# A change to a kernel

A Trainium2 kernel in raw Bass. Each change is traced through the code before it is run; then its result is given, and at the end why.

## The inputs

From the reference program:

~~~python
kernel_name = 'mk_xattn_ffn_d2_seqx_r8_12bbb5'
~~~

The reference program's inputs, by name, type and shape:

~~~text
x: float32 [4, 512, 128]
ctx_1024: float32 [4, 32, 128]
L0_xattn_ln_m_g: float32 [128]
L0_xattn_ln_m_b: float32 [128]
L0_xattn_ln_l_g: float32 [128]
L0_xattn_ln_l_b: float32 [128]
L0_xattn_Wq: float32 [128, 1024]
L0_xattn_Wkv: float32 [128, 2048]
L0_xattn_Wout: float32 [1024, 128]
L0_ffn_router_w: float32 [128, 8]
L0_ffn_router_b: float32 [8]
L0_ffn_w1: float32 [8, 128, 1024]
L0_ffn_w2: float32 [8, 512, 128]
L1_xattn_w_q: float32 [128, 128]
L1_xattn_w_kv: float32 [128, 16]
L1_xattn_w_concat: float32 [128, 128]
L1_ffn_Wr: float32 [128, 8]
L1_ffn_Wg: float32 [8, 128, 256]
L1_ffn_Wu: float32 [8, 128, 256]
L1_ffn_Wd: float32 [8, 256, 128]
~~~

## The kernel

This version passes the check below. Parts that the changes do not touch are left out, as marked.

~~~python
from contextlib import ExitStack
import concourse.bass as bass
from concourse import mybir
F32 = mybir.dt.float32
F32R = mybir.dt.float32r
I32 = mybir.dt.int32
U32 = mybir.dt.uint32
ALU = mybir.AluOpType
ACT = mybir.ActivationFunctionType
AX = mybir.AxisListType
P = 128
BANK = 512
EPS = 1e-5
class Steps:
    def __init__(self, sem, names):
        self.sem, self.names = sem, names
    def at(self, run, name):
        return self.sem, run * len(self.names) + self.names.index(name) + 1
def rounds(background, order, steps, lanes):
    for _ in range(steps):
        for job in background[:lanes]:
            try:
                name = next(job)
            except StopIteration:
                background.remove(job)
                continue
            if name is not None:
                order.append(name)
def build(nc, x, ctx, lnm_g, lnm_b, lnl_g, lnl_b, Wq, Wkv, Wout, rw, rb, w1, w2, cq, ckv, cc, Wr, Wg, Wu, Wd, out):
    B, S, D = x.shape
    M = ctx.shape[1]
    INNER = Wq.shape[1]
    DH = 64
    H = INNER // DH
    E = rw.shape[1]
    F_B = w2.shape[1]
    F_D = Wd.shape[1]
    HC = 16
    DC = D // HC
    TPB = S // P
    NT = B * TPB
    KT = S // P
    TOPS_OF = TPB + 1
    PAIRS = H // 2
    N = B * S
    ROW = D + 2
    TILES_B = (N - E) // P + E
    TILES_D = (2 * N - E) // P + E
    KNOWN = [(B - 1, B), (2, 3, B)]
    FIRST = [(0, *(-(-((w + 1) * k * S - E * (P - 1)) // P) - w for k in KNOWN[w][:-1])) for w in range(2)]
    EARLY = [FIRST[0][1], FIRST[1][1]]
    LAG = (1, 2)
    GROUP = 4
    RING = 12
    OTS = GROUP + 2
    ALL = B * PAIRS
    assert D == P and B * M == P and S == BANK and HC * M == BANK
    with ExitStack() as stack:
        def sb(name, *shape, dt=F32):
            return stack.enter_context(nc.sbuf_tensor(name, [P, *shape], dt))
        def sem(name):
            return stack.enter_context(nc.semaphore(name))
        X = sb("X", NT, D)
        NRM = sb("NRM", TPB, ROW)
        WC = sb("WC", 4, D)
        WKREP = WC[:, 3, :]
        CTX, CTXN, CT = (WC[:, i, :] for i in range(3))
        STATS = sb("STATS", B, TPB, 6)
        MV = sb("MV", B, TPB, 2)
        RSTD = sb("RSTD", B, TPB)
        NMR = sb("NMR", B, TPB)
        MINUS_HALF = sb("MINUS_HALF", TPB)
        IDENT = sb("IDENT", P)
        ONES = sb("ONES", P)
        GAINS = sb("GAINS", 4)
        GROWS = WC[0:4, 3, :]
        XT = sb("XT", S)
        CTRAW = sb("CTRAW", P)
        WOUT = sb("WOUT", PAIRS, D)
        KCH = sb("KCH", PAIRS, P, dt=F32R)
        KCF = sb("KCF", PAIRS, P)
        TOPS = sb("TOPS", TPB, 2, 2)
        TOPT = sb("TOPT", P + 16 * TPB)
        MINUS = sb("MINUS", P, dt=F32R)
        with ExitStack() as queries:
            QF = queries.enter_context(nc.sbuf_tensor("QF", [P, GROUP, S], F32))
            TOPROW = queries.enter_context(nc.sbuf_tensor("TOPROW", [P, GROUP, S], F32R))
        BIG = sb("BIG", 3, KT * INNER)
        V = BIG[:, 1:3, :].rearrange("p k (t n) -> p k t n", t=KT)
        VC = sb("VC", B, PAIRS // GROUP, P)
        PT = sb("PT", 4, KT, S)
        PTT = PT[:, :, :, :].rearrange("p a k n -> p (a k n)").rearrange("p (r t h n) -> p r t h n", r=2, t=KT, h=2)
        PTC = sb("PTC", 2, 2, S)
        PSUMS = sb("PSUMS", 2, 2, S)
        ROWS_F = sb("ROWS_F", GROUP + 1, 32)
        REC = sb("REC", S)
        RECS = sb("RECS", S, dt=F32R)
        SPREAD_F = PT[:, 2, 0, :].rearrange("p (a n) -> p a n", a=GROUP)
        MINUS_F = PT[:, 2, 1, 0:P]
        SPREAD = sb("SPREAD", GROUP, P, dt=F32R)
        OT = sb("OT", OTS, S)
        RW = sb("RW", 2, E)
        RB = sb("RB", E)
        RBT = RB[:, :].unsqueeze(1).broadcast_to([P, TPB, E])
        TIE = sb("TIE", TPB, E)
        ROUT = sb("ROUT", 2, 6, TPB, E)
        RSM = sb("RSM", 2, 8, TPB)
        PLACE = sb("PLACE", 2, 3, TPB, E)
        SLOT = sb("SLOT", 2, 2, TPB, dt=I32)
        RUN = sb("RUN", 2, NT + 1, E)
        LOWER = sb("LOWER", P)
        TOKEN = sb("TOKEN", 2 * NT)
        EMPTY = sb("EMPTY", ROW)
        LIST_ROWS = [E * N + TILES_B * P, E * N + TILES_D * P]
        NUMBERS = [sb(f"NUMBERS_{w}", LIST_ROWS[i] // P, dt=I32)[:, :] for i, w in enumerate("bd")]
        LIN = sb("LIN", E * NT)
        INCL = sb("INCL", E, E)
        TAB = sb("TAB", 4, E)
        ROW_OF = sb("ROW_OF", TILES_D, dt=I32)
        DONE = sb("DONE", E)
        NEXT = sb("NEXT", E)
        LINB = sb("LINB", TILES_D)
        W_OF = sb("W_OF", TILES_D, dt=I32)
        KREP = PT[:, 1, 0, 0:P]
        VREP = sb("VREP", B, DC)
        with ExitStack() as first:
            def sb1(name, *shape, dt=F32):
                return first.enter_context(nc.sbuf_tensor(name, [P, *shape], dt))
            WA = sb1("WA", 3, INNER)
            XF = sb1("XF", 2, S)
            QH = sb1("QH", 2, S, dt=F32R)
            KH = sb1("KH", 2, S, dt=F32R)
            KF = sb1("KF", 2, S)
        W2ALL = sb("W2ALL", E * F_B)
        SIL = sb("SIL", 3, BANK)
        XGT = sb("XGT", 3, P)
        XG = sb("XG", RING, ROW)
        PASSED = sb("PASSED", TILES_D, E)
        SHIFT = sb("SHIFT", TILES_D, E)
        HAS = sb("HAS", E, NT)
        TAB8 = sb("TAB8", E, E)
        LINROW = sb("LINROW", 2, TILES_D)
        WS = sb("WS", 4, BANK)
        YS = sb("YS", 8, P)
        CMASK = sb("CMASK", HC)
        CMASK4 = sb("CMASK4", 4)
        CTREP = PT[:, 0, 2, :].rearrange("p (b c k) -> p b c k", b=B, c=4)
        C_BUFS = PTC[:, :, :, :].rearrange("p a b n -> p (a b n)")
        KBD = C_BUFS[:, 0:B * P].rearrange("p (b h k) -> p b h k", b=B, h=4)
        TOPC = C_BUFS[:, BANK:2 * BANK].rearrange("p (t c n) -> p t c n", t=TPB, c=4)
        TOPROWC = C_BUFS[:, 2 * BANK:3 * BANK]
        MINUSC = C_BUFS[:, 3 * BANK:3 * BANK + P]
        VBD = C_BUFS[:, 3 * BANK + P:3 * BANK + P + B * 32].rearrange("p (b n) -> p b n", b=B)
        SUMBD = C_BUFS[:, 3 * BANK + P + B * 32:3 * BANK + P + (B + 1) * 32]
        PSUM = stack.enter_context(nc.psum_tensor("PSUM", [P, 8, BANK], F32))
        W1G, W1U = BIG[:, 0, :], BIG[:, 1, :]
        WGUALL = BIG[:, 0, :]
        WDALL = BIG[:, 1, 0:E * 2 * F_D]
        INTS = [PSUMS[:, 0, i, 0:E * NT].bitcast(I32) for i in range(2)]
        TOKEN_INTS = PSUMS[:, 0, 0, E * NT:E * NT + NT].bitcast(I32)
        NORMS = [BIG[:, 2, i * TPB * ROW:(i + 1) * TPB * ROW] for i in range(2 * B - 1)]
        NORM = [NORMS[b].rearrange("p (t n) -> p t n", t=TPB) for b in range(B)]
        NORM2 = [NORMS[B + b].rearrange("p (t n) -> p t n", t=TPB) for b in range(B - 1)] + [NRM[:, :, :]]
        FEAT = [OT[:, b, :] for b in range(B)]
        QT = [NORMS[b][:, 0:S] for b in range(B)]
        OC = PSUMS[:, :, 0, :]
        def dram(name, rows, width):
            return nc.dram_tensor(name, [rows, width], F32, kind="Internal").ap()
        LIST = [dram("lists_b", E * N + TILES_B * P, ROW), dram("lists_d", E * N + TILES_D * P, ROW)]
        RES = [dram("results_b", N + LIST_ROWS[0], D), dram("results_d", 2 * N + LIST_ROWS[1], D)]
# ... lines 171 to 183 left out
        CONST = Steps(sem("consts"), ["ident0", "ident", "half", "ones", "empty", "numbers", "topt", "minus0", "rows0", "spread0",
# ... lines 185 to 192 left out
        RUN_OF = {name: i for i, name in enumerate(runs)}
        LN = Steps(sem("ln"), ["stats", "aggr"])
        LNP = Steps(sem("ln_pool"), ["eps", "less", "rstd", "bias"])
        s_nrm = sem("normed")
        LNB = [Steps(sem(f"ln_{b}"), ["stats", "aggr"]) for b in range(B)]
        LNBP = [Steps(sem(f"ln_pool_{b}"), ["eps", "less", "rstd", "bias"]) for b in range(B)]
# ... lines 199 to 203 left out
        TURN_OF = {name: i + 1 for i, name in enumerate(turns)}
        s_tr = sem("lane_turned")
        CTD = Steps(sem("ctx_dve"), ["ct", "raw"])
# ... lines 207 to 212 left out
        s_qp, s_kp = sem("queries"), sem("keys")
        s_qh, s_qf, s_kh, s_kf = sem("queries_rounded"), sem("queries_kept"), sem("keys_rounded"), sem("keys_kept")
        s_top, s_max, s_comb = sem("top_scores"), sem("half_max"), sem("row_max")
        s_topt, s_toprow = sem("max_turned"), sem("max_rows")
        s_sc, s_exp = sem("scores"), sem("exps")
# ... lines 218 to 233 left out
        TABLES = Steps(sem("tables"), ["has", "used", "mul", "shift", "incl", "incl2", "passed", "moved", "row", "row_of",
                                       "exp", "w_of"])
        EARLY_TABLES = Steps(sem("early_tables"), ["has", "used", "mul", "shift", "incl", "incl2", "passed", "moved", "row",
                                                   "row_of", "exp", "w_of", "done", "next", "base"])
        MID_TABLES = Steps(sem("mid_tables"), EARLY_TABLES.names)
# ... lines 239 to 243 left out
        CMASKS = Steps(sem("masks"), ["one", "from", "head", "topc", "minus0", "minus1", "minus2", "minus3", "minus4"])
        CD = Steps(sem("kv_dve"), ["wk", "ctrep", "krep", "vrep", "mask4"])
        CP = Steps(sem("kv_pe"), ["k", "v"])
        s_kb, s_vb = sem("kb"), sem("vb")
        s_taken = [sem("taken_b"), sem("taken_d")]
        CPP = [Steps(sem(f"c_pe{b}"), ["turn", "q", "top", "topturn", "scores", "sums", "pv", "made"]) for b in range(B)]
        CPA = [Steps(sem(f"c_act{b}"), ["feat", "q", "toprow", "exp0", "exp1"]) for b in range(B)]
        CPD = [Steps(sem(f"c_dve{b}"), ["top0", "top1", "rec", "normed"]) for b in range(B)]
        s_cadd = sem("c_added")
        TAKES_BANKS = {"values", "context_values", "qk", "top", "max_turn", "scores", "context_scores", "context_sums", "spread", "out", "a_turn", "r0_turn", "r0_logits", "r0_run"}
        ITERATION = (
# ... lines 255 to 257 left out
        def put(i, at, name, a):
            beside[i].setdefault(at, []).append((name, a))
# ... lines 260 to 314 left out
        last = 2 * B - 1
# ... lines 316 to 330 left out
        order_a, place, out_at, sums_at = [], 0, {}, {}
# ... lines 332 to 345 left out
        SCORED = {step: i + 1 for i, step in enumerate(scored)}
        def scores_of(i):
            return SCORED["scores", (i, KT - 1)]
        def context_of(g):
            return SCORED["context_scores", g]
# ... lines 351 to 358 left out
        def rows_done(which, b):
            return s_sent[which][b % 2], 16 * TPB * (which + 1) * (b // 2 + 1)
        def over_e(v):
            return v.unsqueeze(2).broadcast_to([P, TPB, E])
        def stage(which):
            FF, tiles = (F_B, TILES_B) if which == 0 else (F_D, TILES_D)
            return FF, tiles, 0 if which == 0 else TILES_B
        HIDT = WS
        def tables_of(which, j):
            level = FIRST[which].index(j)
            steps = (EARLY_TABLES, MID_TABLES)[level] if level < len(FIRST[which]) - 1 else TABLES
            return steps, which if steps is not MID_TABLES else 0
        def table_made(which, j, name):
            steps, run = tables_of(which, j)
            return steps.at(run, name)
        def tile_banks(which, j):
            if which == 0:
                return (3 if j == 1 else 7, (2, 0)[j % 2], (6, 5)[j % 2]) if j < EARLY[0] else (6 + j % 2, (2, 0)[j % 2], 4 + j % 2)
            return (6, 5)[j] if j < 2 else 7, j % 3, (6, 3)[j % 2], 4 + j % 2
        def fetched(g):
            return s_x[g % 8], 16 * (g // 8 + 1)
        def scattered(g):
            return s_y[g % 8], 16 * (g // 8 + 1)
# ... lines 382 to 420 left out
            def gates_of(first, end):
                sp.dma_start(W1G.rearrange("p (e n) -> p e n", e=E)[:, first:end, :],
                             w1[first:end, :, 0:F_B].rearrange("e p n -> p e n")).then_inc(ld_w1, 16)
# ... lines 424 to 538 left out
            def send(which, b, rows, parts):
                for k, t in parts:
                    pool.indirect_dma_start(
                        LIST[which], bass.IndirectOffsetOnAxis(ap=SLOT[:, b % 2, k, t:t + 1].bitcast(U32), axis=0),
                        rows[k][:, t, :], None).then_inc(s_sent[which][b % 2], 16)
            def scatter(which, j):
                g = stage(which)[2] + j
                pool.wait_ge(s_ysc, g + 1)
                pool.indirect_dma_start(
                    RES[which], bass.IndirectOffsetOnAxis(ap=XG[:, g % RING, D:D + 1].bitcast(U32), axis=0),
                    YS[:, g % 8, :], None).then_inc(s_y[g % 8], 16)
# ... lines 550 to 618 left out
        def scalar_program(act):
            def normalise(run, j, src, dst, n, made=LNP, normed=s_nrm):
                act.wait_ge(*made.at(run, "bias"))
                for t in range(n):
                    last = act.activation(dst(t), src(t), ACT.Identity, scale=RSTD[:, j, t:t + 1], bias=NMR[:, j, t:t + 1])
                last.then_inc(normed, 1)
            def x_of(b):
                return lambda t: X[:, b * TPB + t, :]
            def nrm(t):
                return NRM[:, t, 0:D]
            normalise(RUN_OF["ctx"], 1, lambda t: CTX, lambda t: CTXN, 1)
            def round_context_keys(part):
                act.wait_ge(s_kc, part + 1)
                act.activation(KCH[:, part * GROUP:(part + 1) * GROUP, :].rearrange("p n m -> p (n m)"), PSUM[:, 7 - part, :],
                               ACT.Copy).then_inc(s_kch, 1)
            def keep_weights(j):
                if j in (0, EARLY[0]):
                    act.wait_ge(*(TABLES if j else EARLY_TABLES).at(0, "w_of"))
                if j == 0:
                    act.wait_ge(ld_w1, 80)
                if j >= 2:
                    act.wait_ge(s_gu, j - 1)
                at = act.value_load(W_OF[0:1, j:j + 1], min_val=0, max_val=(E - 1) * BANK)
                act.activation(WS[:, 2 * (j % 2):2 * (j % 2) + 2, :], BIG[:, 0:2, bass.ds(at, BANK)], ACT.Copy).then_inc(s_ws, 1)
            def silu(which, j):
                FF, n_tiles, before = stage(which)
                g = before + j
                act.wait_ge(s_gu, g + 1)
                if which == 0 and j >= 3 or which == 1 and j < 3:
                    act.wait_ge(s_dn, g - 2)
                act.activation(SIL[:, g % 3, 0:FF], PSUM[:, tile_banks(which, j)[1], 0:FF], ACT.Silu).then_inc(s_sil, 1)
            def keep_hidden(j):
                g = TILES_B + j
                act.wait_ge(s_th, j + 1)
                act.activation(HIDT[:, j % 4, 0:F_D], PSUM[:, tile_banks(1, j)[3], 0:F_D], ACT.Copy).then_inc(s_ht, 1)
            def experts(which, first):
                n_tiles = stage(which)[1]
                if which == 0:
                    keep_weights(first)
                    keep_weights(first + 1)
                for j in range(first, n_tiles + which):
                    if j < n_tiles:
                        silu(which, j)
                    if which == 0 and j + 2 < n_tiles:
                        keep_weights(j + 2)
                    if which == 1 and j > first:
                        keep_hidden(j - 1)
            normalise(RUN_OF["a", 0], 0, x_of(0), nrm, TPB)
            round_context_keys(0)
            act.wait_ge(*CONST.at(0, "minus2"))
            act.activation(MINUS[:, :], MINUS_F, ACT.Copy).then_inc(s_const_r, 1)
            for name, a, place, banks in order_a:
                if name == "values":
                    b, kt = a
                    act.wait_ge(s_vp, b * KT + kt + 1)
                    if b >= 2:
                        act.wait_ge(s_pv, (b - 1) * PAIRS)
                    act.activation(V[:, b % 2, kt, :].rearrange("p (a n) -> p a n", a=2), PSUM[:, place:place + 2, :],
                                   ACT.Copy).then_inc(s_v, 1)
                elif name == "context_values":
                    act.wait_ge(s_vctx, 1)
                    act.activation(VC[:, :, :, :].rearrange("p (a b) g n -> p a (b g n)", a=2), PSUM[:, place:place + 2, :],
                                   ACT.Copy).then_inc(s_vc, 1)
                elif name == "context_keys":
                    round_context_keys(a)
                elif name == "spread_rounded":
                    act.wait_ge(*CONST.at(0, "spread"))
                    act.activation(SPREAD[:, :, :], SPREAD_F, ACT.Copy).then_inc(s_const_r, 1)
                elif name == "qk":
                    act.wait_ge(s_qp, a + 1)
                    if a >= 2:
                        act.wait_ge(s_top, TOPS_OF * (a - 1))
                    act.activation(QH[:, a % 2, :], PSUM[:, place, :], ACT.Copy).then_inc(s_qh, 1)
                    if a >= GROUP:
                        act.wait_ge(s_sc, context_of(a // GROUP - 1))
                    act.activation(QF[:, a % GROUP, :], PSUM[:, place, :], ACT.Copy).then_inc(s_qf, 1)
                elif name == "max_turn":
                    act.wait_ge(s_topt, a + 1)
                    if a >= GROUP:
                        act.wait_ge(s_sc, context_of(a // GROUP - 1))
                    act.activation(TOPROW[:, a % GROUP, :], PSUM[:, place, :], ACT.Copy).then_inc(s_toprow, 1)
                elif name == "scores":
                    i, kt = a
                    act.wait_ge(s_sc, SCORED[name, a])
                    if i >= 2 and kt == 0:
                        act.wait_ge(s_pv, i - 1)
                        act.wait_ge(s_ps, 3 * (i - 1))
                    if i == 1 and kt == 0:
                        act.wait_ge(s_const_r, 2)
                    act.activation(PTT[:, i % 2, kt], PSUM[:, place:place + 2, :], ACT.Exp, scale=DH ** -0.5).then_inc(s_exp, 1)
                elif name == "context_scores":
                    act.wait_ge(s_sc, context_of(a))
                    if a >= 2:
                        act.wait_ge(s_bc, 4 * (a - 2) + 2)
                        act.wait_ge(s_rows, GROUP // 2 * (a - 1))
                    act.activation(PTC[:, a % 2], PSUM[:, place:place + 2, :], ACT.Exp, scale=DH ** -0.5).then_inc(s_exp, 1)
                elif name == "pv" and a[1] == KT - 1:
                    i = a[0]
                    act.wait_ge(s_pv, i + 1)
                    if i >= OTS:
                        act.wait_ge(s_out, (i - OTS) // GROUP + 1)
                    act.activation(OT[:, i % OTS, :], PSUM[:, 6, :], ACT.Copy).then_inc(s_ot, 1)
                elif name == "one_over" and a[1] == 0:
                    g = a[0]
                    act.wait_ge(s_rows, GROUP // 2 * (g + 1))
                    if g:
                        act.wait_ge(s_recl, g)
                    act.activation(REC[0:64, :], PSUM[0:64, 7, :], ACT.Copy).then_inc(s_half, 1)
                elif name == "one_over" and a[1] == 3:
                    g = a[0]
# ... lines 729 to 785 left out
        def vector_program(dve):
            def x_of(b):
                return lambda t: X[:, b * TPB + t, :]
            def features(b, bank):
                dve.wait_ge(s_tr, TURN_OF["a", b])
                dve.wait_ge(s_gk, 1)
                if b >= 2:
                    dve.wait_ge(s_kp, (b - 1) * PAIRS)
                    dve.wait_ge(s_vp, (b - 1) * KT)
                dve.tensor_scalar(XF[:, b % 2, :], PSUM[:, bank, :], GAINS[:, 0:1], GAINS[:, 1:2], ALU.mult, ALU.add).then_inc(s_xf, 1)
            def mean_and_variance(run, j, src, n, lane=LN, normed=s_nrm):
                if run:
                    dve.wait_ge(normed, run)
                for t in range(n):
                    last = dve.bn_stats(STATS[:, j, t, :], src(t))
                last.then_inc(lane.sem, 1)
                dve.wait_ge(*lane.at(run, "stats"))
                for t in range(n):
                    last = dve.bn_aggr(MV[:, j, t, :], STATS[:, j, t, :])
                last.then_inc(lane.sem, 1)
# ... lines 806 to 811 left out
            def keep_context_keys(part):
                dve.wait_ge(s_kch, part + 1)
                dve.tensor_copy(KCF[:, part * GROUP:(part + 1) * GROUP, :].rearrange("p n m -> p (n m)"),
                                PSUM[:, 7 - part, :]).then_inc(s_kcf, 1)
# ... lines 816 to 840 left out
                def after(name):
                    dve.wait_ge(*steps.at(run, name))
                def tell(i):
                    i.then_inc(steps.sem, 1)
# ... lines 845 to 910 left out
            def add_to_x(b, bank, made, added, before):
                xb = X[:, b * TPB:(b + 1) * TPB, :]
                dve.wait_ge(*made)
                if before:
                    dve.wait_ge(*before)
                dve.tensor_tensor(xb, xb, PSUM[:, bank, :].rearrange("p (t n) -> p t n", t=TPB), ALU.add).then_inc(added, 1)
# ... lines 917 to 927 left out
                def after(name):
                    dve.wait_ge(*steps.at(run, name))
                def tell(i):
                    i.then_inc(steps.sem, 1)
# ... lines 932 to 992 left out
            TABLE_PARTS = ("used", "shift", "passed", "moved", "rows", "columns")
            LATER_PARTS = [(1, part) for part in (*TABLE_PARTS, "base")] + [(2, part) for part in TABLE_PARTS]
            def keep_x(which, j):
                g = stage(which)[2] + j
                dve.wait_ge(s_tx, g + 1)
                if g >= 3 and (which == 0 or j < 3):
                    dve.wait_ge(s_gu, g - 2)
                dve.tensor_copy(XGT[:, g % 3, :], PSUM[:, tile_banks(which, j)[0], 0:P]).then_inc(s_xt, 1)
            def gated(which, j):
                FF, n_tiles, before = stage(which)
                bank = tile_banks(which, j)[1]
                up = PSUM[:, bank + 1, :] if FF == BANK else PSUM[:, bank, FF:2 * FF]
                sl = SIL[:, (before + j) % 3, 0:FF]
                dve.wait_ge(s_sil, before + j + 1)
                dve.tensor_tensor(sl, sl, up, ALU.mult).then_inc(s_hid, 1)
            def scaled(which, j):
                g = stage(which)[2] + j
                dve.wait_ge(s_dn, g + 1)
                if g >= 8:
                    dve.wait_ge(*scattered(g - 8))
                dve.tensor_scalar(YS[:, g % 8, :], PSUM[:, tile_banks(which, j)[2], 0:D], XG[:, g % RING, D + 1:D + 2], None,
                                  ALU.mult).then_inc(s_ysc, 1)
# ... lines 1015 to 1027 left out
            for name, a, place, banks in order_a:
# ... lines 1029 to 1036 left out
                elif name == "qk":
                    dve.wait_ge(s_kp, a + 1)
                    if a >= 2:
                        dve.wait_ge(s_sc, scores_of(a - 2))
                    dve.tensor_copy(KH[:, a % 2, :], PSUM[:, place + 1, :]).then_inc(s_kh, 1)
                    dve.tensor_copy(KF[:, a % 2, :], PSUM[:, place + 1, :]).then_inc(s_kf, 1)
                elif name == "top":
                    i, c = a
                    dve.wait_ge(s_top, TOPS_OF * i + c + 1)
                    if i and c == 0:
                        dve.wait_ge(s_comb, i)
# ... lines 1048 to 1053 left out
                elif name == "max_turn":
                    dve.wait_ge(s_max, TOPS_OF * (a + 1))
                    if a:
                        dve.wait_ge(s_topt, a)
# ... lines 1058 to 1061 left out
                elif name == "one_over":
                    g, c = a
                    cols = slice(c * P, (c + 1) * P)
                    if c == 0:
                        dve.wait_ge(s_half, g + 1)
                        dve.tensor_tensor(REC[0:64, :], REC[0:64, :], PSUM[64:128, 7, :], ALU.add).then_inc(s_sums, 1)
                        dve.wait_ge(s_sums, g + 1)
                    dve.reciprocal(REC[0:64, cols], REC[0:64, cols]).then_inc(s_rec, 1)
                    if c == 3:
                        if g == 2 * B - 1:
                            tables(0, 0, "rows")
                        dve.wait_ge(s_rech, g + 1)
                        dve.wait_ge(s_rec, 4 * (g + 1))
                        dve.tensor_tensor(RECS[64:128, :], REC[0:64, :], RECS[0:64, :].bitcast(F32), ALU.subtract).then_inc(s_recl, 1)
                elif name == "spread":
                    dve.wait_ge(s_bc, 4 * (a // GROUP) + 3 + a % GROUP // 2)
# ... lines 1078 to 1131 left out
            def take_back(which, k, b):
                xb = X[:, b * TPB:(b + 1) * TPB, :]
                dve.wait_ge(s_back[k][b], 32 if which == 1 and k == 0 else 16)
                if k:
                    dve.wait_ge(s_taken[which], b + 1)
                else:
                    dve.wait_ge(*((s_add, 2 * (b + 1)) if which == 0 else (s_cadd, b + 1)))
                dve.tensor_tensor(xb, xb, PT[:, 2 * k, b, :].rearrange("p (t n) -> p t n", t=TPB), ALU.add).then_inc(s_taken[which], 1)
            for name, a in order_c:
# ... lines 1141 to 1154 left out
                elif name == "c_pv":
# ... lines 1156 to 1161 left out
                    if a >= 2:
                        dve.wait_ge(*CPP[a - 2].at(0, "made"))
                    dve.tensor_tensor(OC[:, a % 2, :], PSUM[:, 4, :], REC[:, :], ALU.mult).then_inc(CPD[a].sem, 1)
                elif name == "c_proj":
                    add_to_x(a, 7, CPP[a].at(0, "made"), s_cadd, (s_taken[0], a + 1))
# ... lines 1167 to 1183 left out
        def tensor_program(pe):
            free = {i: None for i in range(8)}
            def claim(*banks):
                for bank in banks:
                    if free[bank]:
                        pe.wait_ge(*free[bank])
            def release(banks, by):
                for bank in banks:
                    free[bank] = by
            def turned(bank, src, n, done):
                claim(bank)
                for t in range(n):
                    last = pe.transpose(PSUM[:, bank, t * P:(t + 1) * P], src(t), IDENT[:, :])
                last.then_inc(done, 1)
            def keep_busy(bank, n):
                claim(bank)
                for _ in range(n):
                    pe.matmul(PSUM[:, bank, :], MINUS[:, :], SPREAD[:, :, :], start=True, stop=True)
            column = [{}, {}]
            def read_column(which, j):
                column[which][j] = pe.value_load(W_OF[0:1, j:j + 1], min_val=0, max_val=(E - 1) * BANK)
            def turn_x(which, j):
                g = stage(which)[2] + j
                bank = tile_banks(which, j)[0]
                pe.wait_ge(*fetched(g))
                claim(bank)
                if j in FIRST[which]:
                    pe.wait_ge(*table_made(which, j, "w_of"))
                    read_column(which, j)
                pe.transpose(PSUM[:, bank, 0:P], XG[:, g % RING, 0:D], IDENT[:, :]).then_inc(s_tx, 1)
                free[bank] = s_xt, g + 1
            def gate_up(which, j):
# ... lines 1216 to 1222 left out
                if which == 0:
                    pe.wait_ge(s_ws, g + 1)
                    for f in range(2 * FF // P):
                        n, c = divmod(f * P, BANK)
                        last = pe.matmul(PSUM[:, bank + n, c:c + P], WS[:, 2 * (g % 2) + n, c:c + P], XGT[:, g % 3, :],
                                         start=True, stop=True)
# ... lines 1229 to 1237 left out
            def turn_h(j):
                g = TILES_B + j
                bank = tile_banks(1, j)[3]
                pe.wait_ge(s_hid, g + 1)
                if j < 2:
                    claim(bank)
                for f in range(F_D // P):
                    last = pe.transpose(PSUM[:, bank, f * P:(f + 1) * P], SIL[:, g % 3, f * P:(f + 1) * P], IDENT[:, :])
                last.then_inc(s_th, 1)
                free[bank] = s_ht, j + 1
# ... lines 1248 to 1285 left out
            def turn_nrm(run, bank, free_by):
                pe.wait_ge(s_nrm, run + 1)
                turned(bank, lambda t: NRM[:, t, 0:D], TPB, s_tr)
                free[bank] = free_by
            def context_keys(part):
                claim(7 - part)
                for pr in range(part * GROUP, (part + 1) * GROUP):
                    c = slice(pr * P, (pr + 1) * P)
                    last = pe.matmul(PSUM[:, 7 - part, pr % GROUP * P:(pr % GROUP + 1) * P], WA[:, 1, c], CT, start=True, stop=True)
                last.then_inc(s_kc, 1)
                free[7 - part] = s_kcf, part + 1
# ... lines 1297 to 1300 left out
            for name, a, place, banks in order_a:
# ... lines 1302 to 1306 left out
                elif name == "values":
# ... lines 1308 to 1314 left out
                    for n in range(2):
                        last = pe.matmul(PSUM[:, place + n, :], XF[:, k, cols], WA[:, 2, n * BANK:(n + 1) * BANK], start=True, stop=True)
# ... lines 1317 to 1328 left out
                elif name == "qk":
# ... lines 1330 to 1335 left out
                    for w, made in enumerate((s_qp, s_kp)):
                        pe.matmul(PSUM[:, place + w, :], WA[:, w, c], XF[:, k, :], start=True, stop=True).then_inc(made, 1)
                    release(mine[0:1], (s_qf, a + 1))
                    release(mine[1:2], (s_kf, a + 1))
                elif name == "top":
                    i, c = a
                    b, pr = divmod(i, PAIRS)
                    if c == 0:
                        pe.wait_ge(s_qh, i + 1)
                        pe.wait_ge(s_kh, i + 1)
# ... lines 1346 to 1349 left out
                    else:
                        if i % GROUP == 0 and i < PAIRS:
                            pe.wait_ge(s_kch, i // GROUP + 1)
                        for t in range(TPB):
                            for h in range(2):
                                r = slice(DH * h, DH * h + DH)
                                last = pe.matmul(PSUM[:, place + h, t * M:(t + 1) * M], QH[r, i % 2, t * P:(t + 1) * P],
                                                 KCH[r, pr, b * M:(b + 1) * M], start=True, stop=True)
                    last.then_inc(s_top, 1)
                    release(mine, (s_max, TOPS_OF * i + c + 1))
                elif name == "max_turn":
# ... lines 1361 to 1365 left out
                elif name == "scores":
                    i, kt = a
                    k, pr = i % 2, i % PAIRS
                    if kt == 0:
                        pe.wait_ge(s_qf, i + 1)
                        pe.wait_ge(s_kf, i + 1)
                        if i == 0:
                            pe.wait_ge(s_const_r, 1)
                    for step in range(2):
                        if (kt, step) == (0, 1):
                            pe.wait_ge(s_toprow, i + 1)
                        for h in range(2):
                            r = slice(DH * h, DH * h + DH)
                            c = slice(kt * P, (kt + 1) * P)
                            lhs = (KF[r, k, c], MINUS[r, :])[step]
                            rhs = (QF[r, i % GROUP, :], TOPROW[r, i % GROUP, :])[step]
                            last = pe.matmul(PSUM[:, place + h, :], lhs, rhs, start=step == 0, stop=step == 1)
                    last.then_inc(s_sc, 1)
                    release(mine, (s_exp, SCORED[name, a]))
                elif name == "context_scores":
                    b, half = divmod(a, 2)
                    ctx_b = slice(b * M, (b + 1) * M)
                    pe.wait_ge(s_qf, GROUP * (a + 1))
                    if b == 0:
                        pe.wait_ge(s_kcf, half + 1)
                    for step in range(2):
                        if step:
                            pe.wait_ge(s_toprow, GROUP * (a + 1))
                        for p in range(GROUP):
                            for h in range(2):
# ... lines 1396 to 1398 left out
                                last = pe.matmul(PSUM[p * M:(p + 1) * M, place + h, :], lhs, rhs, start=step == 0, stop=step == 1)
                    last.then_inc(s_sc, 1)
                    release(mine, (s_exp, context_of(a)))
                elif name == "pv":
                    i, kt = a
                    b, pr = divmod(i, PAIRS)
                    if kt == 0:
                        pe.wait_ge(s_exp, scores_of(i))
                        pe.wait_ge(s_v, (b + 1) * KT)
                        if i:
# ... lines 1409 to 1432 left out
                elif name == "rows":
# ... lines 1434 to 1447 left out
                    if a == ALL - 1:
                        pe.wait_ge(s_exp, scores_of(a))
                        for kt in range(2, KT):
                            for h in range(2):
# ... lines 1452 to 1466 left out
                elif name == "out":
# ... lines 1468 to 1472 left out
                    for t in range(TPB):
                        for c in range(GROUP):
                            last = pe.matmul(PSUM[:, place, t * P:(t + 1) * P], OT[:, (GROUP * a + c) % OTS, t * P:(t + 1) * P],
                                             WOUT[:, (GROUP * a + c) % PAIRS, :], start=c == 0, stop=c == GROUP - 1)
# ... lines 1477 to 1484 left out
                elif name == "r0_logits":
# ... lines 1486 to 1488 left out
                    for t in range(TPB):
                        last = pe.matmul(PSUM[:, place, t * E:(t + 1) * E], XT[:, t * P:(t + 1) * P], RW[:, 0, :],
                                         start=True, stop=True)
                    last.then_inc(RP0.sem, 1)
                    release(mine, RD0.at(a, "logits"))
                elif name == "r0_run":
# ... lines 1495 to 1498 left out
                    pe.matmul(PSUM[:, place, 0:TPB * E], LOWER[:, :], hot, start=True, stop=True)
                    pe.matmul(PSUM[:, place, TPB * E:2 * TPB * E], ONES[:, :], hot, start=True, stop=True).then_inc(RP0.sem, 1)
                    release(mine, RD0.at(a, "place"))
                elif name == "kv":
                    pe.wait_ge(*CD.at(0, "ctrep"))
                    claim(2)
                    pe.matmul(PSUM[:, 2, 0:P], WKREP, CTRAW[:, :], start=True, stop=True).then_inc(CP.sem, 1)
                    for b in range(B):
                        last = pe.matmul(PSUM[:, 2, P + b * DC:P + (b + 1) * DC], CTREP[:, b, :, :], WC[:, 2, DC:2 * DC],
# ... lines 1508 to 1517 left out
            for name, a in order_c:
# ... lines 1519 to 1522 left out
                elif name == "c_q":
# ... lines 1524 to 1527 left out
                    pe.matmul(PSUM[:, 6, :], WC[:, 0, :], FEAT[a], start=True, stop=True).then_inc(CPP[a].sem, 1)
                    free[6] = CPA[a].at(0, "q")
                elif name == "c_top":
# ... lines 1531 to 1533 left out
                    for t in range(TPB):
                        for c in range(4):
                            r = slice(32 * c, 32 * c + 32)
                            last = pe.matmul(PSUM[:, c, t * P:(t + 1) * P], QT[a][r, t * P:(t + 1) * P], KBD[r, a, :, :],
                                             start=True, stop=True)
                    last.then_inc(CPP[a].sem, 1)
                    free[0] = free[1] = CPD[a].at(0, "top0")
                    free[2] = free[3] = CPD[a].at(0, "top1")
# ... lines 1542 to 1545 left out
                elif name == "c_scores":
# ... lines 1547 to 1549 left out
                    for step in range(2):
                        if step:
                            pe.wait_ge(*CPA[a].at(0, "toprow"))
                        for c in range(4):
                            r = slice(32 * c, 32 * c + 32)
                            last = pe.matmul(PSUM[:, c, :], (KBD[r, a, :, :], MINUSC[r, :])[step], (QT[a][r, :], TOPROWC[r, :])[step],
                                             start=step == 0, stop=step == 1)
                    last.then_inc(CPP[a].sem, 1)
                    free[0] = free[1] = CPA[a].at(0, "exp0")
                    free[2] = free[3] = CPA[a].at(0, "exp1")
                elif name == "c_pv":
                    pe.wait_ge(*CPA[a].at(0, "exp1"))
                    pe.wait_ge(s_vb, a + 2)
                    for bank, columns in ((5, SUMBD), (4, VBD[:, a, :])):
                        claim(bank)
                        for c in range(4):
                            last = pe.matmul(PSUM[32 * c:32 * c + 32, bank, :], columns, PT[:, 2 + a % 2, c, :], start=True, stop=True)
                        last.then_inc(CPP[a].sem, 1)
                    free[4], free[5] = CPD[a].at(0, "normed"), CPD[a].at(0, "rec")
                elif name == "c_proj":
                    pe.wait_ge(*CPD[a].at(0, "normed"))
                    claim(7)
                    for t in range(TPB):
                        last = pe.matmul(PSUM[:, 7, t * P:(t + 1) * P], OC[:, a % 2, t * P:(t + 1) * P], WC[:, 1, :],
                                         start=True, stop=True)
                    last.then_inc(CPP[a].sem, 1)
                    free[7] = s_cadd, a + 1
                elif name == "r_turn":
# ... lines 1578 to 1580 left out
                elif name == "r_logits":
                    pe.wait_ge(*RA1[a].at(0, "xf"))
                    claim(7)
                    for t in range(TPB):
                        last = pe.matmul(PSUM[:, 7, t * E:(t + 1) * E], FEAT[a][:, t * P:(t + 1) * P], RW[:, 1, :],
                                         start=True, stop=True)
                    last.then_inc(RP1[a].sem, 1)
                    free[7] = RD1[a].at(0, "logits")
                elif name == "r_run":
# ... lines 1590 to 1592 left out
                    pe.matmul(PSUM[:, 7, 0:TPB * E], LOWER[:, :], both, start=True, stop=True)
                    pe.matmul(PSUM[:, 7, TPB * E:2 * TPB * E], ONES[:, :], both, start=True, stop=True).then_inc(RP1[a].sem, 1)
                    free[7] = RD1[a].at(0, "place")
            experts(1, 0)
        with nc.Block() as block:
            @block.sync
            def _(eng):
                sync_program(eng)
            @block.gpsimd
            def _(eng):
                pool_program(eng)
            @block.scalar
            def _(eng):
                scalar_program(eng)
            @block.vector
            def _(eng):
                vector_program(eng)
            @block.tensor
            def _(eng):
                tensor_program(eng)
_INS = ['x', 'ctx_1024', 'L0_xattn_ln_m_g', 'L0_xattn_ln_m_b', 'L0_xattn_ln_l_g', 'L0_xattn_ln_l_b', 'L0_xattn_Wq',
        'L0_xattn_Wkv', 'L0_xattn_Wout', 'L0_ffn_router_w', 'L0_ffn_router_b', 'L0_ffn_w1', 'L0_ffn_w2', 'L1_xattn_w_q',
        'L1_xattn_w_kv', 'L1_xattn_w_concat', 'L1_ffn_Wr', 'L1_ffn_Wg', 'L1_ffn_Wu', 'L1_ffn_Wd']
def kernel(**inputs):
# ... lines 1617 to 1622 left out
    for name in _INS:
        a = _np.ascontiguousarray(inputs[name])
        arrays[f"in_{name}"] = a
        args.append(nc.dram_tensor(f"in_{name}", a.shape, _mybir.dt.from_np(a.dtype), kind="ExternalInput").ap())
    shape = _np.shape(inputs["x"])
    args.append(nc.dram_tensor("out_x", shape, _mybir.dt.float32, kind="ExternalOutput").ap())
# ... lines 1629 to 1631 left out
~~~

## The check

Each version is built for the chip and then run in the instruction-level simulator with its race detector on. The run must end, and the outputs must be finite and agree with the reference within bounds. A version can fail by a data race, a semaphore race, a deadlock, NaN or inf, wrong values, a read of memory that it has not written, or a refusal by the build. The simulator fills memory that was never written with NaN and refuses most reads of bytes that still belong to an earlier tile.

## Change 1, to the kernel above

~~~diff
--- before.py
+++ after.py
@@ -129,19 +129,20 @@
             WA = sb1("WA", 3, INNER)
             XF = sb1("XF", 2, S)
             QH = sb1("QH", 2, S, dt=F32R)
+            QL = sb1("QL", 2, S, dt=F32R)
             KH = sb1("KH", 2, S, dt=F32R)
-            KF = sb1("KF", 2, S)
+            KL = sb1("KL", 2, S, dt=F32R)
         W2ALL = sb("W2ALL", E * F_B)
         SIL = sb("SIL", 3, BANK)
         XGT = sb("XGT", 3, P)
         XG = sb("XG", RING, ROW)
+        WS = sb("WS", 4, BANK)
+        YS = sb("YS", 8, P)
         PASSED = sb("PASSED", TILES_D, E)
         SHIFT = sb("SHIFT", TILES_D, E)
         HAS = sb("HAS", E, NT)
         TAB8 = sb("TAB8", E, E)
         LINROW = sb("LINROW", 2, TILES_D)
-        WS = sb("WS", 4, BANK)
-        YS = sb("YS", 8, P)
         CMASK = sb("CMASK", HC)
         CMASK4 = sb("CMASK4", 4)
         CTREP = PT[:, 0, 2, :].rearrange("p (b c k) -> p b c k", b=B, c=4)
@@ -211,7 +212,7 @@
         s_vctx, s_vc = sem("v_ctx"), sem("v_ctx_kept")
         s_vp, s_v = sem("values"), sem("values_kept")
         s_qp, s_kp = sem("queries"), sem("keys")
-        s_qh, s_qf, s_kh, s_kf = sem("queries_rounded"), sem("queries_kept"), sem("keys_rounded"), sem("keys_kept")
+        s_qkh, s_qkl = sem("qk_high"), sem("qk_low")
         s_top, s_max, s_comb = sem("top_scores"), sem("half_max"), sem("row_max")
         s_topt, s_toprow = sem("max_turned"), sem("max_rows")
         s_sc, s_exp = sem("scores"), sem("exps")
@@ -687,11 +688,13 @@
                 elif name == "qk":
                     act.wait_ge(s_qp, a + 1)
                     if a >= 2:
-                        act.wait_ge(s_top, TOPS_OF * (a - 1))
-                    act.activation(QH[:, a % 2, :], PSUM[:, place, :], ACT.Copy).then_inc(s_qh, 1)
+                        act.wait_ge(s_sc, scores_of(a - 2))
+                    act.activation(QH[:, a % 2, :], PSUM[:, place, :], ACT.Copy).then_inc(s_qkh, 1)
+                    act.wait_ge(s_kp, a + 1)
+                    act.activation(KH[:, a % 2, :], PSUM[:, place + 1, :], ACT.Copy).then_inc(s_qkh, 1)
                     if a >= GROUP:
                         act.wait_ge(s_sc, context_of(a // GROUP - 1))
-                    act.activation(QF[:, a % GROUP, :], PSUM[:, place, :], ACT.Copy).then_inc(s_qf, 1)
+                    act.activation(QF[:, a % GROUP, :], PSUM[:, place, :], ACT.Copy).then_inc(s_qkh, 1)
                 elif name == "max_turn":
                     act.wait_ge(s_topt, a + 1)
                     if a >= GROUP:
@@ -1035,11 +1038,11 @@
                     dve.wait_ge(*CONST.at(0, "iota1"))
                     dve.tensor_copy(LIN[:, :], INTS[1][:, :]).then_inc(s_lin, 1)
                 elif name == "qk":
-                    dve.wait_ge(s_kp, a + 1)
-                    if a >= 2:
-                        dve.wait_ge(s_sc, scores_of(a - 2))
-                    dve.tensor_copy(KH[:, a % 2, :], PSUM[:, place + 1, :]).then_inc(s_kh, 1)
-                    dve.tensor_copy(KF[:, a % 2, :], PSUM[:, place + 1, :]).then_inc(s_kf, 1)
+                    dve.wait_ge(s_qkh, 3 * a + 2)
+                    dve.tensor_tensor(KL[:, a % 2, :], PSUM[:, place + 1, :], KH[:, a % 2, :].bitcast(F32),
+                                      ALU.subtract).then_inc(s_qkl, 1)
+                    dve.wait_ge(s_qkh, 3 * a + 3)
+                    dve.tensor_tensor(QL[:, a % 2, :], PSUM[:, place, :], QH[:, a % 2, :].bitcast(F32), ALU.subtract).then_inc(s_qkl, 1)
                 elif name == "top":
                     i, c = a
                     dve.wait_ge(s_top, TOPS_OF * i + c + 1)
@@ -1195,6 +1198,10 @@
                 for t in range(n):
                     last = pe.transpose(PSUM[:, bank, t * P:(t + 1) * P], src(t), IDENT[:, :])
                 last.then_inc(done, 1)
+            def halves(dst, stationary, moving, start=True, stop=True):
+                for n in range(0, P, 64):
+                    last = pe.matmul(dst[n:n + 64], stationary[:, n:n + 64], moving, start=start, stop=stop)
+                return last
             def keep_busy(bank, n):
                 claim(bank)
                 for _ in range(n):
@@ -1224,8 +1231,7 @@
                     pe.wait_ge(s_ws, g + 1)
                     for f in range(2 * FF // P):
                         n, c = divmod(f * P, BANK)
-                        last = pe.matmul(PSUM[:, bank + n, c:c + P], WS[:, 2 * (g % 2) + n, c:c + P], XGT[:, g % 3, :],
-                                         start=True, stop=True)
+                        last = halves(PSUM[:, bank + n, c:c + P], WS[:, 2 * (g % 2) + n, c:c + P], XGT[:, g % 3, :])
                 else:
                     if j == 0:
                         pe.wait_ge(ld_d1, 32)
@@ -1291,7 +1297,7 @@
                 claim(7 - part)
                 for pr in range(part * GROUP, (part + 1) * GROUP):
                     c = slice(pr * P, (pr + 1) * P)
-                    last = pe.matmul(PSUM[:, 7 - part, pr % GROUP * P:(pr % GROUP + 1) * P], WA[:, 1, c], CT, start=True, stop=True)
+                    last = halves(PSUM[:, 7 - part, pr % GROUP * P:(pr % GROUP + 1) * P], WA[:, 1, c], CT)
                 last.then_inc(s_kc, 1)
                 free[7 - part] = s_kcf, part + 1
             pe.wait_ge(*CTD.at(0, "ct"))
@@ -1313,7 +1319,7 @@
                         if b == 0:
                             pe.wait_ge(ld_wv, 16)
                     for n in range(2):
-                        last = pe.matmul(PSUM[:, place + n, :], XF[:, k, cols], WA[:, 2, n * BANK:(n + 1) * BANK], start=True, stop=True)
+                        last = halves(PSUM[:, place + n, :], XF[:, k, cols], WA[:, 2, n * BANK:(n + 1) * BANK])
                     last.then_inc(s_vp, 1)
                     release(mine, (s_v, b * KT + kt + 1))
                 elif name == "context_values":
@@ -1334,15 +1340,13 @@
                     if a == 0:
                         pe.wait_ge(ld_wq, 16)
                     for w, made in enumerate((s_qp, s_kp)):
-                        pe.matmul(PSUM[:, place + w, :], WA[:, w, c], XF[:, k, :], start=True, stop=True).then_inc(made, 1)
-                    release(mine[0:1], (s_qf, a + 1))
-                    release(mine[1:2], (s_kf, a + 1))
+                        halves(PSUM[:, place + w, :], WA[:, w, c], XF[:, k, :]).then_inc(made, 1)
+                    release(mine, (s_qkl, 2 * a + 2))
                 elif name == "top":
                     i, c = a
                     b, pr = divmod(i, PAIRS)
                     if c == 0:
-                        pe.wait_ge(s_qh, i + 1)
-                        pe.wait_ge(s_kh, i + 1)
+                        pe.wait_ge(s_qkh, 3 * i + 2)
                     if c < TPB:
                         for h in range(2):
                             r = slice(DH * h, DH * h + DH)
@@ -1367,25 +1371,24 @@
                     i, kt = a
                     k, pr = i % 2, i % PAIRS
                     if kt == 0:
-                        pe.wait_ge(s_qf, i + 1)
-                        pe.wait_ge(s_kf, i + 1)
+                        pe.wait_ge(s_qkl, 2 * i + 2)
                         if i == 0:
                             pe.wait_ge(s_const_r, 1)
-                    for step in range(2):
-                        if (kt, step) == (0, 1):
+                    for step in range(4):
+                        if (kt, step) == (0, 3):
                             pe.wait_ge(s_toprow, i + 1)
                         for h in range(2):
                             r = slice(DH * h, DH * h + DH)
                             c = slice(kt * P, (kt + 1) * P)
-                            lhs = (KF[r, k, c], MINUS[r, :])[step]
-                            rhs = (QF[r, i % GROUP, :], TOPROW[r, i % GROUP, :])[step]
-                            last = pe.matmul(PSUM[:, place + h, :], lhs, rhs, start=step == 0, stop=step == 1)
+                            lhs = (KH[r, k, c], KL[r, k, c], KH[r, k, c], MINUS[r, :])[step]
+                            rhs = (QH[r, k, :], QH[r, k, :], QL[r, k, :], TOPROW[r, i % GROUP, :])[step]
+                            last = pe.matmul(PSUM[:, place + h, :], lhs, rhs, start=step == 0, stop=step == 3)
                     last.then_inc(s_sc, 1)
                     release(mine, (s_exp, SCORED[name, a]))
                 elif name == "context_scores":
                     b, half = divmod(a, 2)
                     ctx_b = slice(b * M, (b + 1) * M)
-                    pe.wait_ge(s_qf, GROUP * (a + 1))
+                    pe.wait_ge(s_qkh, 3 * GROUP * (a + 1))
                     if b == 0:
                         pe.wait_ge(s_kcf, half + 1)
                     for step in range(2):
@@ -1472,8 +1475,8 @@
                     pe.wait_ge(s_on, 4 * (a + 1))
                     for t in range(TPB):
                         for c in range(GROUP):
-                            last = pe.matmul(PSUM[:, place, t * P:(t + 1) * P], OT[:, (GROUP * a + c) % OTS, t * P:(t + 1) * P],
-                                             WOUT[:, (GROUP * a + c) % PAIRS, :], start=c == 0, stop=c == GROUP - 1)
+                            last = halves(PSUM[:, place, t * P:(t + 1) * P], OT[:, (GROUP * a + c) % OTS, t * P:(t + 1) * P],
+                                          WOUT[:, (GROUP * a + c) % PAIRS, :], start=c == 0, stop=c == GROUP - 1)
                     last.then_inc(s_out, 1)
                     release(mine, (s_add, a + 1))
                 elif name == "a_turn":
@@ -1487,8 +1490,7 @@
                     if a == 0:
                         pe.wait_ge(ld_r, 48)
                     for t in range(TPB):
-                        last = pe.matmul(PSUM[:, place, t * E:(t + 1) * E], XT[:, t * P:(t + 1) * P], RW[:, 0, :],
-                                         start=True, stop=True)
+                        last = halves(PSUM[:, place, t * E:(t + 1) * E], XT[:, t * P:(t + 1) * P], RW[:, 0, :])
                     last.then_inc(RP0.sem, 1)
                     release(mine, RD0.at(a, "logits"))
                 elif name == "r0_run":
@@ -1525,7 +1527,7 @@
                     if a == 0:
                         pe.wait_ge(ld_c, 48)
                     claim(6)
-                    pe.matmul(PSUM[:, 6, :], WC[:, 0, :], FEAT[a], start=True, stop=True).then_inc(CPP[a].sem, 1)
+                    halves(PSUM[:, 6, :], WC[:, 0, :], FEAT[a]).then_inc(CPP[a].sem, 1)
                     free[6] = CPA[a].at(0, "q")
                 elif name == "c_top":
                     pe.wait_ge(*CPA[a].at(0, "q"))
@@ -1534,8 +1536,7 @@
                     for t in range(TPB):
                         for c in range(4):
                             r = slice(32 * c, 32 * c + 32)
-                            last = pe.matmul(PSUM[:, c, t * P:(t + 1) * P], QT[a][r, t * P:(t + 1) * P], KBD[r, a, :, :],
-                                             start=True, stop=True)
+                            last = halves(PSUM[:, c, t * P:(t + 1) * P], QT[a][r, t * P:(t + 1) * P], KBD[r, a, :, :])
                     last.then_inc(CPP[a].sem, 1)
                     free[0] = free[1] = CPD[a].at(0, "top0")
                     free[2] = free[3] = CPD[a].at(0, "top1")
@@ -1552,8 +1553,8 @@
                             pe.wait_ge(*CPA[a].at(0, "toprow"))
                         for c in range(4):
                             r = slice(32 * c, 32 * c + 32)
-                            last = pe.matmul(PSUM[:, c, :], (KBD[r, a, :, :], MINUSC[r, :])[step], (QT[a][r, :], TOPROWC[r, :])[step],
-                                             start=step == 0, stop=step == 1)
+                            last = halves(PSUM[:, c, :], (KBD[r, a, :, :].rearrange("p h k -> p (h k)"), MINUSC[r, :])[step],
+                                          (QT[a][r, :], TOPROWC[r, :])[step], start=step == 0, stop=step == 1)
                     last.then_inc(CPP[a].sem, 1)
                     free[0] = free[1] = CPA[a].at(0, "exp0")
                     free[2] = free[3] = CPA[a].at(0, "exp1")
@@ -1570,8 +1571,7 @@
                     pe.wait_ge(*CPD[a].at(0, "normed"))
                     claim(7)
                     for t in range(TPB):
-                        last = pe.matmul(PSUM[:, 7, t * P:(t + 1) * P], OC[:, a % 2, t * P:(t + 1) * P], WC[:, 1, :],
-                                         start=True, stop=True)
+                        last = halves(PSUM[:, 7, t * P:(t + 1) * P], OC[:, a % 2, t * P:(t + 1) * P], WC[:, 1, :])
                     last.then_inc(CPP[a].sem, 1)
                     free[7] = s_cadd, a + 1
                 elif name == "r_turn":
@@ -1582,8 +1582,7 @@
                     pe.wait_ge(*RA1[a].at(0, "xf"))
                     claim(7)
                     for t in range(TPB):
-                        last = pe.matmul(PSUM[:, 7, t * E:(t + 1) * E], FEAT[a][:, t * P:(t + 1) * P], RW[:, 1, :],
-                                         start=True, stop=True)
+                        last = halves(PSUM[:, 7, t * E:(t + 1) * E], FEAT[a][:, t * P:(t + 1) * P], RW[:, 1, :])
                     last.then_inc(RP1[a].sem, 1)
                     free[7] = RD1[a].at(0, "logits")
                 elif name == "r_run":
~~~

### Trace

1. Hunks in order.
 - Allocation: `QL` and `KL` (F32R, 2 x 512) come in and `KF` goes. `WS` and `YS` move ahead of `PASSED`, `SHIFT`, `HAS`, `TAB8`, `LINROW`.
 - Semaphores: `s_qh, s_qf, s_kh, s_kf` become `s_qkh, s_qkl`.
 - ACT `qk`: writes QH, KH, QF, with one increment each on `s_qkh`; the reuse wait changes.
 - DVE `qk`: two subtracts into KL and QL, on `s_qkl`.
 - PE: new helper `halves`, used in gate_up, context_keys, values, qk, out, r0_logits, c_q, c_top, c_scores, c_proj, r_logits.
 - PE `qk`, `top`, `scores`, `context_scores`: waits on the new counters; scores go from two steps to four.

2. Sizes. `HC * M == BANK` with HC = 16 gives M = 32, so B = 4. S = 512, KT = TPB = 4. INNER = 1024 follows from a values bank pair (`for n in range(2)`, BANK each), so PAIRS = 8 and ALL = 32. `W1G` viewed as `p (e n)` is 4096 wide.

3. The overlay. In `first`, per partition: WA 0-12288, XF to 16384, QH to 20480, QL to 24576, KH to 28672, KL to 32768. It was 28672 in all. The stack then closes and W2ALL and the rest reuse the room. `gates_of` cuts `W1G` into e and n with n = F_B, so E * F_B = 4096: W2ALL 0-16384, SIL to 22528, XGT to 24064, XG (12 x 130 words) to 30304. WS is now 30304-38496, then YS, then PASSED and the tables. Before, PASSED began at 30304, past the 28672 end. Unmoved, it would now share bytes with KL while early tables are made during attention. The move puts every table past 32768. The sum of the later tensors is unchanged and exceeds 32768, so no room is added.

4. Who can write over the new tails? WS[0:2] covers 30304-34400 and meets KL. Its writer is `keep_weights` on ACT. Exps in ACT's pass over `order_a` wait `s_sc` at `SCORED[name, a]`, and `keep_weights` very likely first runs behind the last of them, so every PE read of KL is then complete on ACT's own stream. KL's DVE writes precede them through `s_qkl`. SIL, over QH and QL[0], is ACT's as well and is ordered alike. XGT, on DVE, lies over QL[1]; `dve.wait_ge(s_tx, g + 1)` follows PE transposes issued later than all scores, and the Trainium skill's tensor engine page states that matmuls complete in program order.

5. Is the XG fetch ordered? Its start wait lies in left-out lines. Slot 0 formerly spanned 24064-24584, on KH[1] and KF[0], and slots 1-8 lay on KF, whose last readers were scores 30 and 31. Slots 0-8 now lie on QL, KH and KL, whose last PE readers are the same scores. Slots 9-11 (28744-30304) now meet KL[0], which they did not before. They hold g = 9 to 11, behind slots 0-8 in tile number. The printed lines show no earlier fetch; the exact wait is unseen.

6. ACT and DVE counters. Per a, ACT increments `s_qkh` in the order QH (3a+1), KH (3a+2), QF (3a+3). At a = 0, DVE waits 2 then 3; at a = 17, 53 then 54; at a = 31, 95 then 96. One FIFO engine makes the increments, so a count names one instruction. `s_qkl` is DVE's alone: KL gives 2a+1 and QL 2a+2. PE's `scores` waits 2i+2, both. `top` waits 3i+2, QH and KH. `context_scores` waits 12(a+1): for a = 0 that is 12, the QF of a = 3, after four QF copies. All agree.

7. Does any bank collide in qk? ACT reads `place` once `s_qp` is met while PE writes `place + 1`: different banks. ACT reads `place + 1` for KH only after `s_kp`. DVE reads `place + 1` after 3a+2, while ACT is in `place` for QF. DVE turns to `place` only after 3a+3, when QF has been copied. `release(mine, (s_qkl, 2 * a + 2))` therefore covers all five reads.

8. Reuse of the halved buffers. For a >= 2, ACT waits `scores_of(a - 2)` before writing QH[a % 2] and KH[a % 2]. The dropped `s_top` wait guarded QH against `top`. Score (a-2, 0) at step 3 waits `s_toprow`, whose chain is max_turn, `s_max` at TOPS_OF * (a-1), then `s_top`, so the tops are finished by then. DVE's read of KH for KL(a-2) is ordered by `s_qkl`, which those scores waited for. DVE's new KL and QL writes follow `s_qkh`, hence ACT's wait.

9. Could ACT's new wait close a cycle? Scores (a-2, 3) need banks freed by ACT's exps, so they must stand before qk(a) in ACT's order. The construction of `order_a` is not printed. Evidence: at a = 4 the passing ACT already stopped for `context_of(0)`, and that context step waits `s_toprow` at 4, so max_turn 3 precedes qk(4) in the order. Scores(2) therefore very likely stand ahead too, though their last kt is not shown to. The old DVE held the same target `scores_of(a - 2)`, but in DVE's order, not ACT's. This remains the open risk.

10. Scores operands. Step pairs are KH·QH, KL·QH, KH·QL, MINUS·TOPROW, all F32R on both sides. `start=step == 0, stop=step == 3`; h = 0 and 1 use rows 0-63 and 64-127 with their own banks, so different row tiles never share a bank. `(kt, step) == (0, 3)` awaits TOPROW before its first use. The omitted low·low product is second order. QH, KH and QF are each written before use; KF has no remaining printed reader.

11. DVE legality: each subtract takes one PSUM input and one SBUF input, and the output is F32R, as `RECS` already is from a subtract. Both sides start at partition 0.

12. `halves`: partitions 0-63 and 64-127, stationary columns likewise. Each start clears bits in its own bank and quadrants, as the Trainium skill's PSUM page describes, so the two halves cannot clear each other. In `out`, c = 0 to 3 accumulates within one t before the next start, and data of earlier t are finished. In c_scores, `KBD[...].rearrange("p h k -> p (h k)")` gives 128 sliceable columns; MINUSC is 128 wide; bank c belongs to row tile c alone. In c_top the stationary is the flat QT slice and KBD stays moving, 4 x 32 against 128 output columns. The rest have 128 stationary columns. The increment rides on the second half, and in-order completion covers the first.

13. Weighing: no certain fault was met. The riskiest new access is ACT's overwrite of QH and KH, closed by `act.wait_ge(s_sc, scores_of(a - 2))`, with the order in `order_a` as residual doubt, then the unseen fetch wait. The moved `WS` and `YS` fit the enlarged overlay. Forecast: the version should pass.

Verdict before the run: it passes the check (chance of passing: 83 in 100).

### Result

The version passed the check. It also gave the right result on a Trainium2 chip.

## Why change 1 passed

A near version failed with a data race:

~~~text
RaceCondition: Single-core race (core 0)
WRITE(SHIFT) without proper synchronization with prior op READ(KL) which is PE instruction #2684, but this WRITE is only synchronized with PE instructions through #2681.
Prior Instruction I-9650 :  PE Matmult out=[dt.float32@PSUM_set+1024:[[4096, 128], [1, 512]]] in=[dt.float32r@QH_set+512:[[1024, 64], [1, 512]], dt.float32r@KL_set+640:[[1024, 64], [1, 128]]] start_tensor_calc=False stop_tensor_calc=False tile_size=(64, 128) tile_position=(0, 0) 
[cut]
~~~

From that version to this one:

~~~diff
--- before.py
+++ after.py
@@ -137,4 +137,6 @@
         XGT = sb("XGT", 3, P)
         XG = sb("XG", RING, ROW)
+        WS = sb("WS", 4, BANK)
+        YS = sb("YS", 8, P)
         PASSED = sb("PASSED", TILES_D, E)
         SHIFT = sb("SHIFT", TILES_D, E)
@@ -142,6 +144,4 @@
         TAB8 = sb("TAB8", E, E)
         LINROW = sb("LINROW", 2, TILES_D)
-        WS = sb("WS", 4, BANK)
-        YS = sb("YS", 8, P)
         CMASK = sb("CMASK", HC)
         CMASK4 = sb("CMASK4", 4)
~~~

The easiest place to break was the space behind the short-lived buffers. `QL` and `KL` replace `KF`, so the region closed by `first` grows from 28672 to 32768 bytes per partition, with `KL` at 28672-32768. The tensors declared next reuse those bytes: `W2ALL`, `SIL`, `XGT` and `XG` end at 30304.

In the near version `PASSED` and `SHIFT` came straight after `XG`. With `E` = 8 and `TILES_D` = 39, as the code implies, `PASSED` takes 1248 bytes and `SHIFT` begins at 31552. The message names a PE read of `KL_set+640`, 128 elements, which is bytes 31232-31744: the `kt` = 1 slice of `KL[1]`. It says the `SHIFT` write is synchronized only through PE #2681, while the reader is #2684. The parent kernel had no such clash, since `KF` ended at 28672, below `PASSED`.

The line that keeps it right is `WS = sb("WS", 4, BANK)` moved ahead of the tables. `WS` now takes 30304-38496 and `YS` runs to 42592, so all tables lie beyond `KL`. `WS` is written in `keep_weights`; that this comes after the scores is likely only, as its first call on ACT is not printed.

The deciding rule, from the message, is that a write over reused bytes must be ordered after their last reader.

The trace in hindsight. The forecast was right. Step 3 decided it: unmoved, the tables "would now share bytes with KL while early tables are made during attention", which is the near version's race. One phrase is false, in step 13: `WS` and `YS` "fit the enlarged overlay". The overlay ends at 32768, `WS` ends at 38496 and `YS` lies at 38496-42592, wholly outside; only the head of `WS` meets `KL`. The other numbers recount correctly.

Step 4 rested on unprinted lines for `keep_weights` following the exps of the scores in ACT's order, and step 5 on the unseen fetch wait. Step 9 inferred that the scores stand ahead of `qk` in `order_a`. The pass shows no deadlock there and no reported race in the fetch for this run.

To carry over. When a buffer is added to a scope whose bytes later tensors reuse, recompute in bytes which later tensors now overlap it, and check that each one's first writer is ordered after the last reader of the old buffer; early-written tables belong past the scope's end.
